# A change to a kernel

A Trainium2 kernel in raw Bass. Each change is traced through the code before it is run; then its result is given, and at the end why.

## The inputs

From the reference program:

~~~python
kernel_name = 'mk_adaln_ffn_d4_seqx_r8_4fa4eb'
~~~

The reference program's inputs, by name, type and shape:

~~~text
x: float32 [64, 32, 512]
cond_128: float32 [64, 128]
fside_S_0: float32 [32]
L0_cond_weight: float32 [32, 8, 9]
L0_cond_c_weight: float32 [32, 128]
L0_ffn_W_org: float32 [512, 512]
L0_ffn_lora_down: float32 [8, 512, 64]
L0_ffn_lora_up: float32 [8, 64, 512]
L0_ffn_lora_keys: float32 [8, 128]
L0_ffn_Wq: float32 [128, 512]
L1_cond_W0: float32 [128, 128]
L1_cond_b0: float32 [128]
L1_cond_W1: float32 [128, 128]
L1_cond_b1: float32 [128]
L1_cond_W2: float32 [128, 8]
L1_cond_b2: float32 [8]
L1_cond_weight: float32 [8, 32, 32, 1]
L1_cond_bias_k: float32 [8, 32]
L1_ffn_A_w: float32 [512, 512]
L1_ffn_B_w: float32 [512, 512]
L1_ffn_Wq_w: float32 [16, 512]
L1_ffn_keys: float32 [64, 16]
L2_cond_weight: float32 [32, 8, 9]
L2_cond_c_weight: float32 [32, 128]
L2_ffn_W: float32 [512, 512]
L2_ffn_b: float32 [512]
L2_ffn_A: float32 [512, 32]
L2_ffn_Bmat: float32 [32, 512]
L2_ffn_LiMEs: float32 [8, 32]
L3_cond_W0: float32 [128, 128]
L3_cond_b0: float32 [128]
L3_cond_W1: float32 [128, 128]
L3_cond_b1: float32 [128]
L3_cond_W2: float32 [128, 8]
L3_cond_b2: float32 [8]
L3_cond_weight: float32 [8, 32, 32, 1]
L3_cond_bias_k: float32 [8, 32]
L3_ffn_W: float32 [512, 512]
L3_ffn_bias: float32 [512]
L3_ffn_A: float32 [16, 16, 512]
L3_ffn_Bf: float32 [16, 512, 16]
L3_ffn_coeffs: float32 [16]
L3_ffn_scales: float32 [16]
~~~

## The kernel

This version passes the check below. Parts that the changes do not touch are left out, as marked.

~~~python
from contextlib import ExitStack
import concourse.bass as bass
from concourse import mybir
ALU = mybir.AluOpType
ACT = mybir.ActivationFunctionType
AX = mybir.AxisListType
F32 = mybir.dt.float32
F32R = mybir.dt.float32r
P = 128
B, S, D = 64, 32, 512
R, M = 4, 128
TB = P // S
NT = B // TB
G = 4
NG = NT // G
GB = G * TB
CG = 4
CO = S // CG
E0 = 8
K1 = 8
# ... lines 21 to 33 left out
C_IDENT, C_BLK, C_FSIDE, C_MB, C_MW2, C_MB2, C_KEYS0, C_LIMES, C_SB, C_E3, C_LO, C_ALL = \
    columns(P, TB, 1, 4, 2 * K1, 2 * K1, E0, ZS, 1, 4, 2)
S_COND, S_CTX, S_MW, S_WQ0, S_SLICE, S_ALL = columns(B, 2 * P, 4 * P, D, R * SLICES)
T_A2T, T_LIMEST, T_WQ1, T_KEYS1, T_MBK, T_ALL = columns(D, E2, D, E1, 2 * S)
def build(nc, t_in, out, scratch, scratch_agg, scratch_bias):
    ctx = ExitStack()
    with ctx:
        def sb(name, shape, dt=F32):
            return ctx.enter_context(nc.sbuf_tensor(name, shape, dt))
# ... lines 43 to 45 left out
        WA = [[sb(f"wa{j}_{h}", [P, 4, D], F32R) for h in ("hi", "lo")] for j in range(3)]
        WB_at = -(-nc.sbuf_base // 32) * 32
        WB = [[sb(f"wb{j}_{h}", [P, 4, D], F32R) for h in ("hi", "lo")] for j in range(2)]
        worg, lora_dn, lora_up = WA
# ... lines 50 to 52 left out
        ST = [sb(f"st_{h}", [P, G, D], F32R) for h in ("hi", "lo")]
        def over(name, shape, at, room_at, room, dt=F32):
            size = 4
            for n in shape[1:]:
                size *= n
            assert at + size <= room
            return nc.alloc_sbuf_tensor_at(name, shape, dt, offset=room_at + at)
        def over_wb(name, shape, at):
            return over(name, shape, at, WB_at, 4 * 4 * D * 4)
        def over_st(name, shape, at):
            return over(name, shape, at, ST_at, 2 * G * D * 4)
        def over_up(name, shape, at, dt=F32):
            return over(name, shape, WA_ROOM + at, WA_at, 3 * WA_ROOM // 2, dt)
# ... lines 66 to 72 stand in the diff
        w2T = over_wb("w2T", [E2, NG, G * P], 8 * KB)
        zp = over_wb("zp", [ZS, NG, G * P], 16 * KB)
        w3_raw = over_wb("w3_raw", [P, 4, D], 24 * KB)
        setup = over_st("setup", [P, S_ALL], 0)
        setup32 = over_st("setup32", [Z2, T_ALL], 7 * KB)
        hid = over_st("hid", [P, 2, 2, B], 14 * KB + 512)
        a3_raw = over_st("a3_raw", [P, 2, D], 0)
        b3_raw = over_st("b3_raw", [P, 2, D], 4 * KB)
        b3_scaled = over_st("b3_scaled", [P, 2, D], 8 * KB)
        bmat = over_st("bmat", [ZS + 2, D], 12 * KB)
        bmat_t = over_st("bmat_t", [ZS + 2, D], 14 * KB)
        g1, g2, ge, gate = (over_up(n, [P, G, E1], j * KB) for j, n in enumerate(("g1", "g2", "ge", "gate")))
        scT = over_up("scT", [P, G * P], 4 * KB)
        sc1 = over_up("sc1", [P, G, E1], 14 * KB)
        sl_ring = over_up("sl_ring", [SLICES, G * P], 6 * KB)
        lg = over_up("lg", [P, 8, NT, E2], 8 * KB)
        anc = over_up("anc", [P, NT, 2 * E2], 12 * KB)
        ltop = over_up("ltop", [P, NT, 8], 13 * KB)
        x = sb("x", [P, NT, D])
        raw_org = x[:, NT - G:NT, :]
        F = sb("F", [P, G, D])
        YB_at = [-(-nc.sbuf_base // 32) * 32]
        YB = [[sb(f"y{j}_{h}", [P, R, G * P], F32R) for h in ("hi", "lo")] for j in range(2)]
        Y = YB[0]
        y_all = sb("y_all", [P, R, G * P])
        xf_at = -(-nc.sbuf_base // 32) * 32
        xf = sb("xf", [P, G, TB, M + 2])
        ZP = over("zp_r", [ZS + 2, G * P], 0, xf_at, G * D * 4, F32R)
# ... lines 101 to 106 stand in the diff
        stage = sb("stage", [P, 2, D])
        cst = sb("cst", [P, C_ALL])
        ident = cst[:, C_IDENT:C_IDENT + P]
        ones = sb("ones", [P, P])
        ctx_b = sb("ctx_b", [P, 2, CG, B])
        bias_t = sb("bias_t", [P, 2, B])
        kq0 = sb("kq0", [P, R, E0])
        KQ1 = sb("kq1", [P, R, 2 * E1], F32R)
        SLW = [sb(f"slice_{h}", [P, R, SLICES], F32R) for h in ("hi", "lo")]
        bias3 = sb("bias3", [P, D])
        act_table = sb("act_table", [1, 1])
        att_nm = sb("att_nm", [B, 2])
# ... lines 119 to 126 stand in the diff
        sc_s = sb("sc_s", [GB, 1])
        sc_r = sb("sc_r", [GB, 1])
        coef = sb("coef", [P, 4, GB])
        top = sb("top", [P, G, 2, 8])
        g_nm = sb("g_nm", [P, G])
        g_s = sb("g_s", [P, G])
        g_r = sb("g_r", [P, G])
        sl_top = sb("sl_top", [P, NG])
        sl_diag = sb("sl_diag", [P, NG * 2 * E2])
        amax_all = sb("amax_all", [P, 2])
        ascale = sb("ascale", [P, 2])
        arecip = sb("arecip", [P, 2])
        lgs = sb("lgs", [P, 4, NT])
        e3w = sb("e3w", [P, 2])
        pb = [ctx.enter_context(nc.psum_tensor(f"bank{i}", [P, D], F32)) for i in range(8)]
        NAMES = """cst_in setup_in setup2_in kernels_in conv0_in conv2_in org_in dn_in up_in x_in stage_in w2s_in
# ... lines 143 to 149 stand in the diff
            stage_hi stage_lo
            sct_ps sct_sb sc1_ps sc1_sb top_a took_a top_b took_b top_neg gate_exp gate_sum gate_ready
            z_ps zg_f zt_ps zt_hi zt_lo
            sl_ps sl_sb z2_sb anc_ps anc_sb sl_top sl_diag max_ps max_all anc_eps anc_inv
            lg_step lg_exp lg_sig w_ready wT_ps wT_sb pm_ps zp_ready zp_hi zp_lo ones2_set bm_hi bm_lo bm_m bm_ready delta_ps delta_new
            e3_ready b3_ready w3_ps w3_f w3_hi w3_lo""".split()
        s = {n: sem(n) for n in NAMES}
        block = ctx.enter_context(nc.Block())
        def upto(layer, i, t):
            return G * i + (layer * NT + t + 1)
# ... lines 160 to 163 left out
        def agg_bank(j, h):
            return (2 + h, 3 * h)[j]
# ... lines 166 to 174 left out
            return x[:, bass.ds(i * G + t, 1), :].rearrange("p a n -> p (a n)")
        def y_of(layer, i):
            return YB[i % 2] if layer >= 2 else Y
        @block.sync
        def _(sp):
            sp.dma_start(stage[:, 0, 0:3 * P], t_in["conv0"]).then_inc(s["conv0_in"], 16)
            xh_dram = t_in["x"].rearrange("(n b) i r m -> n (i r) b m", b=TB)
            for t in range(G):
                if t == G // 2:
                    sp.dma_start(raw_org, t_in["worg"]).then_inc(s["org_in"], 16)
# ... lines 185 to 191 stand in the diff
            a1_dram = t_in["a1"].rearrange("p (c n) -> p c n", c=4)
            b1_dram = t_in["b1"].rearrange("p (c n) -> p c n", c=4)
            x_tok = t_in["x"].rearrange("(n b) i r m -> (b i) n (r m)", b=TB)
            for i in range(NG):
                if i == NG - 1:
                    sp.wait_ge(s["org_lo"], 4)
                sp.dma_start(x[:, G * i:G * i + G, :], x_tok[:, G * i:G * i + G, :]).then_inc(s["x_in"], 16)
            def next_xhat(i):
                sp.wait_ge(s["y_ps"], upto(0, i, G - 1))
                for t in range(G):
# ... lines 202 to 215 left out
            agg_dram = scratch_agg.rearrange("j (n b) (i o) -> j (b i) n o", b=TB, o=S)
# ... lines 217 to 224 left out
            w2_dram = t_in["w2"].rearrange("p (c n) -> p c n", c=4)
# ... lines 226 to 242 left out
            sp.dma_start(a3_raw[:, :, :], t_in["a3"]).then_inc(s["b3_in"], 16)
            sp.dma_start(b3_raw[:, :, :], t_in["b3"]).then_inc(s["b3_in"], 16)
            sp.dma_start(w3_raw[:, :, :], t_in["w3"]).then_inc(s["b3_in"], 16)
            sp.dma_start(bmat[:, :], t_in["bmat"]).then_inc(s["b3_in"], 16)
            sp.dma_start(bias3[:, :], t_in["bias3"].broadcast_to((P, D))).then_inc(s["b3_in"], 16)
# ... lines 248 to 262 left out
        def _(act):
            copy = nc.scalar.activation
            act.dma_start(setup[:, 0:S_WQ0], t_in["setup"][:, 0:S_WQ0]).then_inc(s["setup_in"], 16)
            act.dma_start(cst[:, :], t_in["cst"]).then_inc(s["cst_in"], 16)
            act.wait_ge(s["ones_set"], 1)
            nc.scalar.activation(act_table[:, :], ones[0:1, 0:1], ACT.Gelu).then_inc(s["gelu_table"], 1)
            def conv_y_hi(layer, i, r):
                act.wait_ge(s["y_turned"], upto(layer // 2, i, CG - 1))
                y_hi = Y[0] if layer == 0 else y_of(layer, i)[0]
                copy(y_hi[:, r, :], y_all[:, r, :], ACT.Copy).then_inc(s["y_hi"], 1)
            def first_y_hi(r, half):
                part = slice(half * G * P // 2, (half + 1) * G * P // 2)
                act.wait_ge(s["y_turned"] if half else s["y0_turned"], CG)
                copy(Y[0][:, r, part], y_all[:, r, part], ACT.Copy).then_inc(s["y_hi"] if half else s["y0_hi"], 1)
            def gelu(k):
                for j in range(2):
                    act.wait_ge(s["hid_ps"], 2 * k + 2)
                    copy(hid[:, j, k, :], pb[6][:, (2 * k + j) * B:(2 * k + j + 1) * B], ACT.Gelu,
                         bias=cst[:, C_MB + 2 * j + k:C_MB + 2 * j + k + 1]).then_inc(s["hid_sb"], 1)
            def raw_hi(j, raw, c):
                copy(WA[j][0][:, c], raw[:, c, :], ACT.Copy).then_inc(s["raw_hi"], 1)
            def exp0_of(i):
                act.wait_ge(s["sc0_max"], i + 1)
                copy(sc_e[:, :], pb[0][0:GB, 0:E0], ACT.Exp, bias=sc_nm[:, 0:1], accum_out=sc_s[:, 0:1]).then_inc(s["sc0_exp"], 1)
            def coef_copy(i):
                act.wait_ge(s["coef_ps"], i + 1)
                copy(coef[:, :, :], pb[1][:, 0:4 * GB].rearrange("p (c b) -> p c b", c=4), ACT.Copy).then_inc(s["coef_sb"], 1)
            def h_hi(i):
                for c in range(4):
                    act.wait_ge(s["h_f"], 4 * i + (c + 1))
                    copy(ST[0][:, c], F[:, c], ACT.Copy).then_inc(s["h_hi"], 1)
            def stage_hi(dst, i, slot):
                copy(dst[:, bass.ds(i, 1), :].rearrange("p a n -> p (a n)"), stage[:, slot], ACT.Copy).then_inc(s["stage_hi"], 1)
            def stage1_hi(i):
                act.wait_ge(s["stage_in"], 32 * i + 32)
# ... lines 298 to 315 stand in the diff
            act.wait_ge(s["tables_ps"], 3)
            copy(kq0[:, :, :], pb[0][:, 0:R * E0].rearrange("p (r e) -> p r e", r=R), ACT.Copy,
                 scale=1.0 / (S * float(P) ** 0.5)).then_inc(s["kq0_sb"], 1)
            slices = setup[:, S_SLICE:S_ALL].rearrange("p (r e) -> p r e", r=R)
            copy(slices[:, :, ZS:ZS + E2], pb[0][:, R * E0:R * (E0 + E2)].rearrange("p (r e) -> p r e", r=R), ACT.Copy)\
                .then_inc(s["delta_slice_sb"], 1)
# ... lines 322 to 328 stand in the diff
            exp0_of(0)
            act.wait_ge(s["bias_ps"], 1)
            copy(bias_t[:, :, :], pb[1][:, 4 * B:6 * B].rearrange("p (j n) -> p j n", j=2), ACT.Copy).then_inc(s["bias_sb"], 1)
            for h in range(2):
                agg_copy(0, h)
            coef_copy(0)
            for h in range(2):
                agg_copy(1, h)
            act.wait_ge(s["up_in"], 16)
            for c in range(4):
                raw_hi(2, raw_up, c)
            act.wait_ge(s["delta_slice_sb"], 1)
            copy(SLW[0][:, :, :], slices, ACT.Copy).then_inc(s["slice_w_hi"], 1)
# ... lines 342 to 349 left out
            def slice_copy(i):
                act.wait_ge(s["sl_ps"], i + 1)
                copy(sl_ring[ZS:SLICES, :].rearrange("p (j two) -> p j two", two=2),
                     pb[0][ZS:SLICES, :].rearrange("p (j two) -> p j two", two=2)[:, :, 1:2].broadcast_to((2 * E2, G * P // 2, 2)),
# ... lines 354 to 360 left out
            def mix_y(layer, i):
                act.wait_ge(s["bias_sb"], 1)
                for b in range(dve_banks(layer), TB):
# ... lines 364 to 366 left out
                    for t in range(G):
                        batch = (i * G + t) * TB + b
                        last = copy(F[:, b, t * P:(t + 1) * P], pb[b][:, t * P:(t + 1) * P], ACT.Identity,
                                    bias=bias_t[:, layer // 2, batch:batch + 1])
                    last.then_inc(s["mix_f_act"], 1)
            def mix_y_hi(layer, i):
                act.wait_ge(s["mix_turned"], upto(layer // 2, i, TB - 1))
                for r in range(R):
                    copy(y_of(layer, i)[0][:, r, :], y_all[:, r, :], ACT.Copy).then_inc(s["y_hi"], 1)
            mix_y(1, 0)
            mix_y_hi(1, 0)
            for i in range(NG):
                act.wait_ge(s["sct_ps"], i + 1)
                for h in range(2):
                    half = slice(h * G * P // 2, (h + 1) * G * P // 2)
                    copy(scT[:, half], pb[0][:, half], ACT.Copy).then_inc(s["sct_sb"], 1)
                for t in range(G):
                    act.wait_ge(s["top_neg"], i + 1)
                    copy(ge[:, t], sc1[:, t], ACT.Exp, bias=g_nm[:, t:t + 1]).then_inc(s["gate_exp"], 1)
                act.wait_ge(s["w2s_in"], 16 * i + 16)
                stage_hi(w2[0], i, 0)
                for t in range(G):
                    act.wait_ge(s["zt_ps"], G * i + (t + 1))
                    copy(ST[0][:, t], pb[t][:, :], ACT.Copy).then_inc(s["zt_hi"], 1)
# ... lines 391 to 404 left out
            copy(BM[:, :], bmat[:, :], ACT.Copy).then_inc(s["bm_hi"], 1)
            act.wait_ge(s["lg_step"], 4)
            copy(lg[:, 3], lg[:, 2], ACT.Exp).then_inc(s["lg_exp"], 1)
            act.wait_ge(s["lg_step"], 8)
            copy(lg[:, 6], lg[:, 5], ACT.Exp, scale=-2.0).then_inc(s["lg_sig"], 1)
            def mix_w_sb(i):
                act.wait_ge(s["wT_ps"], i + 1)
                copy(w2T[:, i], pb[mix_bank(i)][0:E2, :], ACT.Copy).then_inc(s["wT_sb"], 1)
            def zp_hi(i):
# ... lines 414 to 416 left out
                copy(ZP[0:ZS, :], zp[:, i], ACT.Copy).then_inc(s["zp_hi"], 1)
            def w3_hi(c):
                act.wait_ge(s["w3_f"], c + 1)
                copy(w3[0][:, c], w3_raw[:, c], ACT.Copy).then_inc(s["w3_hi"], 1)
# ... lines 421 to 438 left out
        def _(pool):
            for j in range(CG):
                per_row = t_in["cst"][j * CO:(j + 1) * CO, C_FSIDE:C_FSIDE + 1].unsqueeze(0).broadcast_to((P // CO, CO, 1))
                pool.dma_start(fside[:, j:j + 1], per_row, allow_slow_non_contiguous=True).then_inc(s["fside_in"], 16)
            def lo(dst, v, hi):
                return nc.gpsimd.tensor_tensor(dst, v, hi.bitcast(F32), ALU.subtract)
            def raw_lo(j, raw, c):
                pool.wait_ge(s["raw_hi"], 4 * j + c + 1)
                lo(WA[j][1][:, c], raw[:, c, :], WA[j][0][:, c]).then_inc(s["raw_lo"], 1)
            def h_lo(i):
                for c in range(4):
                    pool.wait_ge(s["h_hi"], 4 * i + (c + 1))
                    lo(ST[1][:, c], F[:, c], ST[0][:, c]).then_inc(s["h_lo"], 1)
            def stage_lo(w, i, slot, n):
# ... lines 453 to 461 stand in the diff
                raw_lo(2, raw_up, c)
            h_lo(0)
            for j, w in enumerate((a1, b1)):
                stage_lo(w, 0, j, j + 1)
            with pool.Fori(1, NG) as i:
                h_lo(i)
                for j, w in enumerate((a1, b1)):
                    stage_lo(w, i, j, 2 * i + (j + 1))
            with pool.Fori(0, NG) as i:
                stage_lo(w2, i, 0, i + (2 * NG + 1))
# ... lines 472 to 475 left out
            lo(BM[2 * Z2:ZS, :], bmat[2 * Z2:ZS, :], BM[2 * Z2:ZS, :]).then_inc(s["bm_lo"], 1)
# ... lines 477 to 481 left out
            for c in range(4):
                pool.wait_ge(s["w3_hi"], c + 1)
                lo(w3[1][:, c], w3_raw[:, c], w3[0][:, c]).then_inc(s["w3_lo"], 1)
# ... lines 485 to 487 left out
                add_bias(i)
        @block.vector
        def _(dve):
            tt, stt, ts = nc.vector.tensor_tensor, nc.vector.scalar_tensor_tensor, nc.vector.tensor_scalar
            nc.vector.memset(ones[:, :], 1.0).then_inc(s["ones_set"], 1)
            nc.vector.memset(KQ1[:, :, :].bitcast(F32), 0.0).then_inc(s["kq1_zero"], 1)
            def conv_w_by_group(k):
                for j in range(CG):
                    rows = slice(32 * j, 32 * j + 32)
                    nc.vector.tensor_copy(conv_w[k][rows, :, :].rearrange("p d (r o) -> p d r o", r=R),
# ... lines 498 to 503 stand in the diff
                   ctx_b[:, layer // 2, j, bass.ds(i * GB, GB)].unsqueeze(2).broadcast_to((P, GB, S)),
                   ALU.add).then_inc(s["y_f"], 1)
            def conv_turn(layer, i, j):
                dve.wait_ge(s["y_f"], upto(layer // 2, i, j))
                nc.vector.transpose(y_all.rearrange("p r (n j o) -> p j n r o", n=GB, j=CG)[:, j], F[:, j]).then_inc(s["y_turned"], 1)
            def conv_y_lo(layer, i, r):
                dve.wait_ge(s["y_hi"], upto(layer, i, r))
                y_hi, y_lo = Y if layer == 0 else y_of(layer, i)
                tt(y_lo[:, r, :], y_all[:, r, :], y_hi[:, r, :].bitcast(F32), ALU.subtract).then_inc(s["y_lo"], 1)
            def sum_rows(r):
                nc.vector.reduce_sum(ysum[:, r, :], y_all[:, r, :].rearrange("p (n o) -> p n o", n=GB), AX.X).then_inc(s["ysum_done"], 1)
            def add_to_x(layer, i, t, scale=None):
# ... lines 516 to 519 left out
                if scale:
                    stt(xt, pb[4 + t][:, :], scale, xt, ALU.mult, ALU.add).then_inc(s["x_new"], 1)
                else:
                    tt(xt, pb[4 + t][:, :], xt, ALU.add).then_inc(s["x_new"], 1)
            def softmax0(i):
# ... lines 525 to 529 left out
                ts(sc_p[:, :, :], sc_e[:, :].unsqueeze(2).broadcast_to((GB, E0, 64)), sc_r[:, 0:1], None, ALU.mult).then_inc(s["coef_p"], 1)
            def experts0(i):
                dve.wait_ge(s["coef_sb"], i + 1)
                for c in range(4):
                    dve.wait_ge(s["h_ps"], 4 * i + (c + 1))
                    tt(F[:, c].rearrange("p (b o) -> p b o", b=GB), pb[(c + 2) % 4][:, :].rearrange("p (b o) -> p b o", b=GB),
                       coef[:, c, :].unsqueeze(2).broadcast_to((P, GB, S)), ALU.mult).then_inc(s["h_f"], 1)
# ... lines 537 to 548 left out
            tt(ctx_b[:, :, :, :], pb[7][:, :].rearrange("p (k j n) -> p k j n", k=2, j=CG),
               fside[:, :].unsqueeze(1).unsqueeze(3).broadcast_to((P, 2, CG, B)), ALU.add).then_inc(s["ctx_ready"], 1)
            dve.wait_ge(s["ctx_ready"], 1)
            HB = GB // 2
            def first_y(j, half):
                part = slice(half * G * P // 2, (half + 1) * G * P // 2)
                dve.wait_ge(s["y_ps"] if half else s["y0_ps"], j + 1)
                tt(F[:, j, part].rearrange("p (n m) -> p n m", n=HB), pb[j][:, part].rearrange("p (n m) -> p n m", n=HB),
                   ctx_b[:, 0, j, half * HB:(half + 1) * HB].unsqueeze(2).broadcast_to((P, HB, S)),
                   ALU.add).then_inc(s["y_f"] if half else s["y0_f"], 1)
            def first_turn(j, half):
                part = slice(half * G * P // 2, (half + 1) * G * P // 2)
                dve.wait_ge(s["y_f"] if half else s["y0_f"], j + 1)
                nc.vector.transpose(y_all[:, :, part].rearrange("p r (n j o) -> p j n r o", n=HB, j=CG)[:, j], F[:, j, part])\
                    .then_inc(s["y_turned"] if half else s["y0_turned"], 1)
            def first_y_lo(r, half):
                part = slice(half * G * P // 2, (half + 1) * G * P // 2)
# ... lines 566 to 578 stand in the diff
            for j in range(2):
                nc.vector.reduce_max(att_nm[:, j:j + 1], pb[6][0:B, 4 * B + j * K1:4 * B + (j + 1) * K1], AX.X, negate=True)\
                    .then_inc(s["att_max"], 1)
            for j in range(2):
                dve.wait_ge(s["att_exp"], j + 1)
# ... lines 584 to 593 stand in the diff
               ALU.subtract).then_inc(s["slice_w_lo"], 1)
            dve.wait_ge(s["conv2_in"], 16)
            conv_w_by_group(1)
            tt(e3w[:, :], cst[:, C_E3:C_E3 + 2], cst[:, C_E3 + 2:C_E3 + 4], ALU.mult).then_inc(s["e3_ready"], 1)
            experts0(0)
            dve.wait_ge(s["x_in"], 16 * NG)
            with dve.Fori(1, NG) as i:
                conv0_y_next(i - 1)
                for j in range(CG):
                    conv_turn(0, i, j)
# ... lines 604 to 615 left out
            def mix_y(layer, i):
                dve.wait_ge(s["bias_sb"], 1)
                for b in range(dve_banks(layer)):
# ... lines 619 to 621 left out
                    tt(F[:, b].rearrange("p (t n) -> p t n", t=G), pb[b][:, :].rearrange("p (t n) -> p t n", t=G),
                       bias_t[:, layer // 2, i * GB:(i + 1) * GB].rearrange("p (t b) -> p t b", t=G)[:, :, b:b + 1]
                       .broadcast_to((P, G, P)), ALU.add).then_inc(s["mix_f_dve"], 1)
# ... lines 625 to 632 left out
            def mix_y_lo(layer, i):
                y_hi, y_lo = y_of(layer, i)
                for r in range(R):
                    dve.wait_ge(s["y_hi"], upto(layer, i, r))
                    tt(y_lo[:, r, :], y_all[:, r, :], y_hi[:, r, :].bitcast(F32), ALU.subtract).then_inc(s["y_lo"], 1)
# ... lines 638 to 644 left out
            def layer1(i):
                group_no = i + 1
                tile_no = [G * i + (t + 1) for t in range(G)]
                def zt_lo(t):
                    dve.wait_ge(s["zt_hi"], tile_no[t])
                    tt(ST[1][:, t], pb[t][:, :], ST[0][:, t].bitcast(F32), ALU.subtract).then_inc(s["zt_lo"], 1)
# ... lines 651 to 657 left out
                ts(g_nm[:, :].unsqueeze(2), top[:, :, 0, 0:1], -1.0, None, ALU.mult).then_inc(s["top_neg"], 1)
# ... lines 659 to 669 left out
                for t in range(G):
                    dve.wait_ge(s["gate_exp"], tile_no[t])
                    stt(gate[:, t], g2[:, t], TAKEN, ge[:, t], ALU.is_equal, ALU.mult, accum_out=g_s[:, t:t + 1])\
# ... lines 673 to 676 left out
                for t in range(G):
# ... lines 678 to 680 left out
                    stt(F[:, t].rearrange("p (e r) -> p e r", e=E1), pb[4 + t][:, :].rearrange("p (e r) -> p e r", e=E1),
                        g_r[:, t:t + 1], gate[:, t].unsqueeze(2).broadcast_to((P, E1, RANK1)), ALU.mult, ALU.mult)\
# ... lines 683 to 705 left out
            def spread_max():
                dve.wait_ge(s["sl_top"], NG)
                tt(sl_diag[ZS:SLICES, :].rearrange("p (i e) -> p i e", i=NG),
                   cst[ZS:SLICES, ZS:SLICES].unsqueeze(1).broadcast_to((2 * E2, NG, 2 * E2)),
                   sl_top[ZS:SLICES, :].unsqueeze(2).broadcast_to((2 * E2, NG, 2 * E2)), ALU.mult).then_inc(s["sl_diag"], 1)
            def split_b():
                ts(bmat_t[ZS:ZS + 2, :], BM[ZS:ZS + 2, :].bitcast(F32), cst[ZS:ZS + 2, C_LO:C_LO + 1], None, ALU.mult).then_inc(s["bm_m"], 1)
                dve.wait_ge(s["bm_m"], 1)
                stt(BM[ZS:ZS + 2, :], bmat[ZS:ZS + 2, :], cst[ZS:ZS + 2, C_LO + 1:C_LO + 2], bmat_t[ZS:ZS + 2, :], ALU.mult, ALU.add)\
                    .then_inc(s["bm_ready"], 1)
            def slices(i):
                dve.wait_ge(s["sl_ps"], i + 1)
                ts(z2[:, i * (G * P):(i + 1) * (G * P)], pb[0][0:ZS, :], 1.0, None, ALU.mult).then_inc(s["z2_sb"], 1)
# ... lines 719 to 768 left out
            for c in range(2):
                ts(b3_scaled[:, c], b3_raw[:, c], e3w[:, c:c + 1], None, ALU.mult).then_inc(s["b3_ready"], 1)
# ... lines 771 to 778 left out
            ts(ascale[:, :], amax_all[:, :], EPS, 2.0, ALU.max, ALU.mult).then_inc(s["anc_eps"], 1)
# ... lines 780 to 788 left out
            def per_tile(v):
                return v.unsqueeze(2).broadcast_to((P, NT, E2))
            def w3_sum(c):
                dve.wait_ge(s["w3_ps"], c + 1)
                tt(w3_raw[:, c], pb[w3_bank(c)][:, :], w3_raw[:, c], ALU.add).then_inc(s["w3_f"], 1)
            then(ts(lg[:, 0], anc[:, :, 0:E2], arecip[:, 0:1], None, ALU.mult))
            then(stt(lg[:, 1], anc[:, :, E2:2 * E2], arecip[:, 1:2], lg[:, 0], ALU.mult, ALU.add))
            then(nc.vector.reduce_max(lgs[:, 0], lg[:, 1], AX.X))
            then(tt(lg[:, 2], lg[:, 1], per_tile(lgs[:, 0]), ALU.subtract))
# ... lines 798 to 801 left out
            then(tt(lg[:, 4], lg[:, 3], per_tile(lgs[:, 2]), ALU.mult))
# ... lines 803 to 806 left out
            then(tt(lg[:, 5], lg[:, 4], ltop[:, :, 1:2].broadcast_to((P, NT, E2)), ALU.subtract))
            w3_sum(1)
            dve.wait_ge(s["lg_sig"], 1)
            then(ts(lg[:, 5], lg[:, 6], 1.0, None, ALU.add))
            then(nc.vector.reciprocal(lg[:, 6], lg[:, 5]))
            then(tt(lg[:, 7], lg[:, 4], lg[:, 6], ALU.mult))
            then(nc.vector.reduce_sum(lgs[:, 1], lg[:, 7], AX.X))
            then(ts(lgs[:, 2], lgs[:, 1], 1e-9, None, ALU.add))
            then(nc.vector.reciprocal(lgs[:, 3], lgs[:, 2]))
            tt(lg[:, 0], lg[:, 7], per_tile(lgs[:, 3]), ALU.mult).then_inc(s["w_ready"], 1)
            def scale_z(i):
                dve.wait_ge(s["pm_ps"], i + 1)
                stt(zp[:, i], pb[limes_bank(i)][0:ZS, :], 0.5, z2[:, i * G * P:(i + 1) * G * P], ALU.mult, ALU.mult).then_inc(s["zp_ready"], 1)
            def zp_lo(i):
                dve.wait_ge(s["zp_hi"], i + 1)
                tt(ZP[Z2:2 * Z2, :], zp[Z2:2 * Z2, i], ZP[Z2:2 * Z2, :].bitcast(F32), ALU.subtract).then_inc(s["zp_lo"], 1)
            def add_delta(i, t):
                dve.wait_ge(s["delta_ps"], G * i + (t + 1))
                xt = x_tile(i, t)
                tt(xt, pb[t][:, :], xt, ALU.add).then_inc(s["delta_new"], 1)
# ... lines 827 to 862 left out
        def _(pe):
            mm = nc.tensor.matmul
            def mm3(out, lh, ll, rh, rl, first, last):
                mm(out, lh, rh, start=first, stop=False, skip_group_check=True)
                mm(out, lh, rl, start=False, stop=False, skip_group_check=True)
                return mm(out, ll, rh, start=False, stop=last, skip_group_check=True)
            def conv(layer, i):
                w = conv_w[layer // 2]
                for d in range(3):
                    for j in range(CG):
                        rows = slice(32 * j, 32 * j + 32)
                        for q in range(M // 32):
                            last = mm(pb[j][32 * q:32 * q + 32, :].rearrange("p (t b m) -> p t b m", t=G, b=TB), w[rows, d, :],
                                      xf[rows, :, :, d + 32 * q:d + 32 * q + 32], start=(d == 0), stop=(d == 2),
                                      tile_position=(32 * j, 32 * q), skip_group_check=True)
                        if d == 2:
                            last.then_inc(s["y_ps"], 1)
            def first_conv(half):
                w, t0 = conv_w[0], half * G // 2
                for d in range(3):
                    for j in range(CG):
                        rows = slice(32 * j, 32 * j + 32)
                        for q in range(M // 32):
                            last = mm(pb[j][32 * q:32 * q + 32, half * G * P // 2:(half + 1) * G * P // 2]
                                      .rearrange("p (t b m) -> p t b m", t=G // 2, b=TB), w[rows, d, :],
                                      xf[rows, t0:t0 + G // 2, :, d + 32 * q:d + 32 * q + 32], start=(d == 0), stop=(d == 2),
                                      tile_position=(32 * j, 32 * q), skip_group_check=True)
                        if d == 2:
                            last.then_inc(s["y_ps"] if half else s["y0_ps"], 1)
# ... lines 892 to 902 left out
            def scores0(i):
                pe.wait_ge(s["ysum_done"], upto(0, i, G - 1))
                for r in range(R):
                    last = mm(pb[0][0:GB, 0:E0], ysum[:, r, :], kq0[:, r, :], start=(r == 0), stop=(r == R - 1), skip_group_check=True)
# ... lines 907 to 943 left out
            for _ in range(WARM_UP):
                mm(pb[3][:, :], KQ1[:, 0, :], KQ1[:, :, :].rearrange("p r e -> p (r e)"), start=True, stop=True)
            pe.wait_ge(s["setup_in"], 16)
            condT = setup[:, S_COND:S_COND + B]
            pe.wait_ge(s["ctx_w"], 2)
            for k in range(2):
                for j in range(CG):
                    at = k * CG + j
                    for q in range(M // 32):
                        last = mm(pb[7][32 * q:32 * q + 32, at * B:(at + 1) * B], ctx_w[:, k, j, :],
                                  condT, start=(at == 0), stop=True, tile_position=(0, 32 * q), skip_group_check=True)
            last.then_inc(s["ctx_ps"], 1)
            def hidden(k):
                for j in range(2):
# ... lines 958 to 964 stand in the diff
                        last = mm(pb[0][:, r * E0:(r + 1) * E0], setup[:, S_WQ0 + r * M:S_WQ0 + (r + 1) * M], cst[:, C_KEYS0:C_KEYS0 + E0],
                                  start=(r == 0), stop=True, skip_group_check=True)
                    elif part == 1:
                        last = mm(pb[0][:, 32 + r * E2:32 + (r + 1) * E2], setup32[:, T_A2T + r * M:T_A2T + (r + 1) * M],
                                  setup32[:, T_LIMEST:T_LIMEST + E2], start=False, stop=True, skip_group_check=True)
                    else:
                        last = mm(pb[0][:, 64 + r * E1:64 + (r + 1) * E1], setup32[0:16, T_WQ1 + r * M:T_WQ1 + (r + 1) * M],
                                  setup32[0:16, T_KEYS1:T_KEYS1 + E1], start=False, stop=True, skip_group_check=True)
                last.then_inc(s["tables_ps"], 1)
            pe.wait_ge(s["conv_w"], CG)
# ... lines 975 to 982 stand in the diff
            pe.wait_ge(s["y0_f"], CG)
            first_conv(1)
            def first_from_y(t, r):
                pe.wait_ge(s["y_hi"] if t >= G // 2 else s["y0_hi"], r + 1)
                pe.wait_ge(s["y_lo"] if t >= G // 2 else s["y0_lo"], r + 1)
                mm3(pb[4 + t][:, :], Y[0][:, r, t * P:(t + 1) * P], Y[1][:, r, t * P:(t + 1) * P],
                    worg[0][:, r, :], worg[1][:, r, :], r == 0, False)
            for r in range(R):
                pe.wait_ge(s["org_lo"], r + 1)
                first_from_y(0, r)
            pe.wait_ge(s["cst_in"], 16)
# ... lines 994 to 999 stand in the diff
            pe.wait_ge(s["ones_set"], 1)
            for j in range(2):
                att_ps = pb[6][0:B, 4 * B + j * K1:4 * B + (j + 1) * K1]
                mm(att_ps, hid[:, j, 1, :], cst[:, C_MW2 + j * K1:C_MW2 + (j + 1) * K1], start=(j == 0), stop=False, skip_group_check=True)
                last = mm(att_ps, ones[0:1, 0:B], cst[0:1, C_MB2 + j * K1:C_MB2 + (j + 1) * K1], start=False, stop=True, skip_group_check=True)
            last.then_inc(s["att_ps"], 1)
            tables(1)
            pe.wait_ge(s["ctx_ready"], 1)
            for r in range(R):
                first_from_y(3, r)
                if r == 1:
                    tables(2)
            pe.wait_ge(s["att_max"], 2)
            pe.wait_ge(s["att_exp"], 2)
# ... lines 1014 to 1020 stand in the diff
            pe.wait_ge(s["delta_slice_sb"], 1)
# ... lines 1022 to 1039 stand in the diff
            pe.wait_ge(s["raw_lo"], 4)
            pe.wait_ge(s["coef_p"], 1)
            coefficients0(0)
            pe.wait_ge(s["sc0_exp"], 1)
            pe.wait_ge(s["agg_sb"], 2)
            mix_kernels(1)
            h0_part(0)
            pe.wait_ge(s["agg_sb"], 4)
            h0_part(1)
            h0_part(2)
# ... lines 1050 to 1053 left out
            def layer0(i):
                for t in range(G - 1):
                    bank_read(0, i, t)
                    from_y(0, i, t, worg, last_group=False)
                scores0(i)
                bank_read(0, i, G - 1)
                from_y(0, i, 3, worg, last_group=False, phases=range(R - 1))
                pe.wait_ge(s["coef_p"], i + 1)
                from_y(0, i, 3, worg, last_group=False, phases=range(R - 1, R))
# ... lines 1063 to 1068 left out
            def mix(layer, i):
                for t in range(G):
                    for b in range(TB):
                        rows = slice(S * b, S * b + S)
                        for q in range(M // 32):
                            last = mm(pb[b][32 * q:32 * q + 32, t * P:(t + 1) * P].rearrange("p (r m) -> p r m", r=R),
                                      agg[rows, i * G + t, :],
                                      x[rows, i * G + t, :].rearrange("p (r q m) -> p q r m", r=R, q=M // 32)[:, q],
                                      start=True, stop=True, tile_position=(S * b, 32 * q), skip_group_check=True)
# ... lines 1078 to 1087 left out
            def turn_z(i, t):
                pe.wait_ge(s["zg_f"], G * i + (t + 1))
                for c in range(4):
                    last = nc.tensor.transpose(pb[t][:, c * P:(c + 1) * P], F[:, t, c * P:(c + 1) * P], ident)
                last.then_inc(s["zt_ps"], 1)
            pe.wait_ge(s["stage_lo"], 2 * NG)
            def layer1(i):
                bank_read(1, i, 0)
                from_y(1, i, 0, a1).then_inc(s["z_ps"], 1)
                for r in range(R):
                    mm(pb[0][:, :], KQ1[:, r, :], Y[0][:, r, :], start=(r == 0), stop=False, skip_group_check=True)
                    last = mm(pb[0][:, :], KQ1[:, r, :], Y[1][:, r, :], start=False, stop=(r == R - 1), skip_group_check=True)
# ... lines 1100 to 1102 left out
                for t in range(G):
                    if t % 2 == 0:
                        pe.wait_ge(s["sct_sb"], 2 * i + (t // 2 + 1))
                    last = nc.tensor.transpose(pb[1][:, t * P:(t + 1) * P], scT[:, t * P:(t + 1) * P], ident)
# ... lines 1107 to 1192 left out
            mm(pb[2][:, 0:NG * 2 * E2], ones[ZS:SLICES, :], sl_diag[ZS:SLICES, :], start=True, stop=True).then_inc(s["max_ps"], 1)
            apply_w2(2, 1, phases=range(3, 4))
            def merge_w3(c):
                for k in range(2):
                    last = mm(pb[w3_bank(c)][:, :], a3_raw[:, k, c * M:(c + 1) * M], b3_scaled[:, k, :], start=(k == 0), stop=(k == 1))
# ... lines 1198 to 1205 left out
            def turn_w(i):
                for t in range(G):
                    last = nc.tensor.transpose(pb[mix_bank(i)][0:E2, t * P:(t + 1) * P], lg[:, 0, G * i + t], ident)
                last.then_inc(s["wT_ps"], 1)
            def mix_limes(i):
                pe.wait_ge(s["wT_sb"], i + 1)
                mm(pb[limes_bank(i)][0:ZS, :], cst[0:E2, C_LIMES:C_LIMES + ZS], w2T[:, i, :], start=True, stop=True).then_inc(s["pm_ps"], 1)
            def deltas(i):
                pe.wait_ge(s["zp_hi"], i + 1)
                pe.wait_ge(s["zp_lo"], i + 1)
                for t in range(G):
                    mm(pb[t][:, :], ZP[:, t * P:(t + 1) * P], BM[:, :], start=True, stop=True).then_inc(s["delta_ps"], 1)
# ... lines 1218 to 1269 left out
def kernel(**inputs):
# ... lines 1271 to 1275 left out
    def dec(w):
        return w.reshape(*w.shape[:-1], M, R).swapaxes(-1, -2).reshape(w.shape)
    def chunks(w):
        return w.reshape(w.shape[0] // P, P, -1).swapaxes(0, 1)
    def banded(w):
        per = w.shape[1]
        out = np.zeros((S, R, 3, R, S), np.float32)
        for d in range(3):
            for rp in range(R):
                for r in range(R):
                    k = R * (d - 1) + rp - r + 4
                    if 0 <= k < w.shape[2]:
                        for g in range(S // per):
                            out[g * per:(g + 1) * per, rp, d, r, g * per:(g + 1) * per] = w[g * per:(g + 1) * per, :, k].T
        return out.reshape(P, 3 * P)
    def pack(rows, width, *parts):
        out = np.zeros((rows, width), np.float32)
        for at, v in parts:
            v = v.reshape(v.shape[0], -1)
            out[:v.shape[0], at:at + v.shape[1]] = v
# ... lines 1296 to 1302 left out
    cst = pack(P, C_ALL,
               (C_IDENT, np.eye(P)),
               (C_BLK, row[:, None] // S == np.arange(TB)),
# ... lines 1306 to 1329 left out
    arrays = {
# ... lines 1331 to 1333 left out
        "kernels": np.stack([a(f"{n}_cond_weight")[..., 0].transpose(0, 2, 1).reshape(K1, S * S) for n in two], 1),
        "x": a("x").reshape(B, S, M, R).transpose(0, 1, 3, 2),
        "conv0": banded(a("L0_cond_weight")),
        "conv2": banded(a("L2_cond_weight")),
        "worg": rows_dec(dec(a("L0_ffn_W_org").T)),
        "lora_dn": rows_dec(a("L0_ffn_lora_down").transpose(1, 0, 2).reshape(D, D)),
        "lora_up": chunks(dec(a("L0_ffn_lora_up").reshape(D, D))),
# ... lines 1341 to 1345 left out
        "a3": chunks(dec(a("L3_ffn_A").reshape(256, D))),
        "b3": chunks(dec(a("L3_ffn_Bf").transpose(0, 2, 1).reshape(256, D))),
# ... lines 1348 to 1351 left out
    t_in = {n: nc.dram_tensor(f"in_{n}", v.shape, mybir.dt.from_np(v.dtype), kind="ExternalInput").ap()
            for n, v in arrays.items()}
    out = nc.dram_tensor("out_x", (B, S, R, M), F32, kind="ExternalOutput").ap()
    scratch = nc.dram_tensor("scratch_x", (B, S, R, M), F32).ap()
    scratch_agg = nc.dram_tensor("scratch_agg", (2, B, S * S), F32).ap()
    scratch_bias = nc.dram_tensor("scratch_bias", (2, B, S), F32).ap()
    build(nc, t_in, out, scratch, scratch_agg, scratch_bias)
    res = run_bass_kernel_spmd(nc, [{f"in_{n}": v for n, v in arrays.items()}], core_ids=[0])
    got = res.results[0]["out_x"]
    return np.ascontiguousarray(got.transpose(0, 1, 3, 2).reshape(B, S, D))
~~~

## The check

Each version is built for the chip and then run in the instruction-level simulator with its race detector on. The run must end, and the outputs must be finite and agree with the reference within bounds. A version can fail by a data race, a semaphore race, a deadlock, NaN or inf, wrong values, a read of memory that it has not written, or a refusal by the build. The simulator fills memory that was never written with NaN and refuses most reads of bytes that still belong to an earlier tile. The race detector takes semaphore waits and drains, with what follows from them, as order. Queue order serves between TensorE's matmuls and transposes, except in the row-tile case below; on another engine it does not order a compute instruction's write after an earlier compute instruction's read, whatever the distance. It also counts as data races, when nothing orders them, two engines on one PSUM bank and 32-partition quadrant, reads included; two matmuls from different row tiles of one tiling mode into one bank and quadrant; and two Pool instructions in which different Q7 cores both read or both write the same 16 partitions, the cores being counted from each operand's start partition. A wait on an engine's compute instruction covers its earlier compute instructions. Most reads of SBUF or PSUM bytes last written under another tensor's name are refused, padding included.

## Change 1, to the kernel above

~~~diff
--- before.py
+++ after.py
@@ -66,7 +66,8 @@
         KB = 1024
         WA_ROOM = 2 * 2 * 4 * D * 4
         raw_dn = over_wb("raw_dn", [P, 4, D], 0)
-        kernels = over_wb("kernels", [K1, 2, S * S], 8 * KB)
+        KS = 64 + K1
+        kernels = over_wb("kernels", [KS, 2, S * S], 8 * KB)
         agg_out = over_wb("agg_out", [B, 2, S * S], 16 * KB)
         raw_up = over_wb("raw_up", [P, 4, D], 24 * KB)
         z2 = over_wb("z2", [ZS, NT * P], 0)
@@ -101,6 +102,11 @@
         BM = over("bmat_r", [ZS + 2, D], 2 * KB, xf_at, G * D * 4, F32R)
         conv_w = [sb(f"conv{j}", [P, 3, R * CO]) for j in range(2)]
         ctx_w = over("ctx_w", [P, 2, CG, R * CO], 2 * 4 * G * P * R, YB_at[0], 4 * 4 * G * P * R)
+        def over_y1(name, shape, at, dt=F32):
+            return over(name, shape, 2 * 4 * G * P * R + at, YB_at[0], 4 * 4 * G * P * R, dt)
+        kern_r = over_y1("kern_r", [KS, 2, S * S], 8 * KB, F32R)
+        att = over_y1("att", [B, 2, 96], 4 * KB)
+        attR = over_y1("att_r3", [KS, 2, B], 5 * KB, F32R)
         fside = sb("fside", [P, CG])
         agg = sb("agg", [P, NT, S])
         sc_p = sb("sc_p", [GB, E0, 64])
@@ -119,8 +125,7 @@
         att_e = sb("att_e", [B, 2, K1])
         att_s = sb("att_s", [B, 2])
         att_r = sb("att_r", [B, 2])
-        att = sb("att", [B, 2, K1])
-        attT = sb("attT", [K1, 2, B])
+        attT = sb("attT", [KS, 2, B])
         ysum = sb("ysum", [P, R, GB])
         sc_nm = sb("sc_nm", [GB, 1])
         sc_e = sb("sc_e", [GB, E0])
@@ -143,7 +148,7 @@
             agg_stored agg_in out_done spill_done b3_in
             ones_set border_set kq1_zero conv_w ctx_w ctx_ps ctx_ready xf_in fside_in
             tables_ps kq0_sb kq1_hi kq1_lo delta_slice_sb slice_w_hi slice_w_lo bias3_added gelu_table
-            hid_ps hid_sb att_ps att_max att_exp att_inv att_ready attT_ps attT_sb
+            hid_ps hid_sb att_ps att_max att_exp att_inv att_ready attT_ps attT_sb att_zero kern_zero kern_hi kern_lo att_hi att_lo
             bias_ps bias_sb agg_ps agg_sb org_lo raw_hi raw_lo
             xf0_in y0_ps y0_f y0_turned y0_hi y0_lo y_ps y_f y_turned mix_f_act mix_f_dve mix_turned y_hi y_lo ysum_done
             sc0_ps sc0_max sc0_exp sc0_inv coef_p coef_ps coef_sb h_ps h_f h_hi h_lo ff_ps x_new
@@ -185,7 +190,9 @@
                 sp.dma_start(xf[:, t, :, 1:M + 1], xh_dram[t]).then_inc(s["xf_in"] if t >= G // 2 else s["xf0_in"], 16)
             sp.dma_start(setup[:, S_WQ0:S_ALL], t_in["setup"][:, S_WQ0:S_ALL]).then_inc(s["setup2_in"], 16)
             sp.dma_start(setup32[:, :], t_in["setup32"]).then_inc(s["setup2_in"], 16)
-            sp.dma_start(kernels[:, :, :], t_in["kernels"]).then_inc(s["kernels_in"], 16)
+            sp.wait_ge(s["kern_zero"], 1)
+            for k in range(3):
+                sp.dma_start(kernels[32 * k:32 * k + K1, :, :], t_in["kernels"]).then_inc(s["kernels_in"], 16)
             sp.dma_start(stage[:, 1, 0:3 * P], t_in["conv2"]).then_inc(s["conv2_in"], 16)
             sp.dma_start(raw_dn[:, :, :], t_in["lora_dn"]).then_inc(s["dn_in"], 16)
             sp.dma_start(raw_up[:, :, :], t_in["lora_up"]).then_inc(s["up_in"], 16)
@@ -298,18 +305,23 @@
                 stage_hi(a1[0], i, 0)
                 stage_hi(b1[0], i, 1)
             act.wait_ge(s["cst_in"], 16)
-            gelu(0)
-            gelu(1)
             act.wait_ge(s["org_in"], 16)
             for c in range(4):
                 raw_hi(0, raw_org, c)
-            for half in range(2):
-                for r in range(R):
-                    first_y_hi(r, half)
+            for r in range(R):
+                first_y_hi(r, 0)
+            gelu(0)
+            gelu(1)
+            for r in range(R):
+                first_y_hi(r, 1)
             for j in range(2):
                 act.wait_ge(s["att_max"], 2)
                 copy(att_e[:, j, :], pb[6][0:B, 4 * B + j * K1:4 * B + (j + 1) * K1], ACT.Exp, bias=att_nm[:, j:j + 1],
                      accum_out=att_s[:, j:j + 1]).then_inc(s["att_exp"], 1)
+            act.wait_ge(s["kernels_in"], 48)
+            for j in range(2):
+                for h in range(2):
+                    copy(kern_r[:, j, h * D:(h + 1) * D], kernels[:, j, h * D:(h + 1) * D], ACT.Copy).then_inc(s["kern_hi"], 1)
             act.wait_ge(s["dn_in"], 16)
             for c in range(4):
                 raw_hi(1, raw_dn, c)
@@ -322,7 +334,8 @@
             act.wait_ge(s["kq1_zero"], 1)
             copy(KQ1[:, :, 0:E1], pb[0][:, 64:64 + R * E1].rearrange("p (r e) -> p r e", r=R), ACT.Copy).then_inc(s["kq1_hi"], 1)
             act.wait_ge(s["attT_ps"], 1)
-            copy(attT[:, :, :], pb[1][0:K1, 0:2 * B].rearrange("p (j b) -> p j b", j=2), ACT.Copy).then_inc(s["attT_sb"], 1)
+            copy(attT[:, :, :], pb[1][0:KS, 0:2 * B].rearrange("p (j b) -> p j b", j=2), ACT.Copy).then_inc(s["attT_sb"], 1)
+            copy(attR[:, :, :], pb[1][0:KS, 0:2 * B].rearrange("p (j b) -> p j b", j=2), ACT.Copy).then_inc(s["att_hi"], 1)
             def agg_copy(j, h):
                 act.wait_ge(s["agg_ps"], 2 * j + h + 1)
                 copy(agg_out[:, j, h * D:(h + 1) * D], pb[agg_bank(j, h)][0:B, :], ACT.Copy).then_inc(s["agg_sb"], 1)
@@ -453,9 +466,13 @@
                 pool.wait_ge(s["stage_hi"], n)
                 lo(w[1][:, bass.ds(i, 1), :].rearrange("p a n -> p (a n)"), stage[:, slot],
                    w[0][:, bass.ds(i, 1), :].rearrange("p a n -> p (a n)")).then_inc(s["stage_lo"], 1)
-            for c in range(4):
-                pool.wait_ge(s["raw_hi"], c + 1)
-                lo(worg[1][:, c], raw_org[:, c, :], worg[0][:, c]).then_inc(s["org_lo"], 1)
+            nc.gpsimd.memset(kernels[:, :, :], 0.0).then_inc(s["kern_zero"], 1)
+            for j in range(2):
+                for h in range(2):
+                    pool.wait_ge(s["kern_hi"], 2 * j + h + 1)
+                    part = slice(h * D, (h + 1) * D)
+                    lo(kern_r[64:KS, j, part], kernels[64:KS, j, part], kern_r[64:KS, j, part]).then_inc(s["kern_lo"], 1)
+            pool.wait_ge(s["kern_lo"], 4)
             for c in range(4):
                 raw_lo(1, raw_dn, c)
             for c in range(4):
@@ -498,6 +515,7 @@
                                           stage[rows, k, 0:3 * P].rearrange("p (d r o) -> p d r o", d=3, r=R)[:, :, :, j * CO:(j + 1) * CO])\
                         .then_inc(s["conv_w"], 1)
             nc.vector.memset(xf[:, :, :, 0:M + 2:M + 1], 0.0).then_inc(s["border_set"], 1)
+            nc.vector.memset(att[:, :, :], 0.0).then_inc(s["att_zero"], 1)
             def conv_y(layer, i, j):
                 dve.wait_ge(s["y_ps"], upto(layer, i, j))
                 tt(F[:, j].rearrange("p (n m) -> p n m", n=GB), pb[j][:, :].rearrange("p (n m) -> p n m", n=GB),
@@ -566,13 +584,21 @@
                 dve.wait_ge(s["y_hi"] if half else s["y0_hi"], r + 1)
                 tt(Y[1][:, r, part], y_all[:, r, part], Y[0][:, r, part].bitcast(F32), ALU.subtract)\
                     .then_inc(s["y_lo"] if half else s["y0_lo"], 1)
+            def org_lo(c):
+                dve.wait_ge(s["raw_hi"], c + 1)
+                tt(worg[1][:, c], raw_org[:, c, :], worg[0][:, c].bitcast(F32), ALU.subtract).then_inc(s["org_lo"], 1)
             for half in range(2):
                 for j in range(CG):
                     first_y(j, half)
                 for j in range(CG):
                     first_turn(j, half)
+                if half == 0:
+                    org_lo(0)
                 for r in range(R):
                     first_y_lo(r, half)
+                    if half == 0 and r < R - 1:
+                        org_lo(r + 1)
+            dve.wait_ge(s["att_zero"], 1)
             for r in range(R):
                 sum_rows(r)
             dve.wait_ge(s["att_ps"], 1)
@@ -584,10 +610,14 @@
                 nc.vector.reciprocal(att_r[:, j:j + 1], att_s[:, j:j + 1]).then_inc(s["att_inv"], 1)
             for j in range(2):
                 dve.wait_ge(s["att_inv"], j + 1)
-                ts(att[:, j, :], att_e[:, j, :], att_r[:, j:j + 1], None, ALU.mult).then_inc(s["att_ready"], 1)
+                ts(att[:, j, :].rearrange("b (k e) -> b k e", k=3)[:, :, 0:K1], att_e[:, j, :].unsqueeze(1).broadcast_to((B, 3, K1)),
+                   att_r[:, j:j + 1], None, ALU.mult).then_inc(s["att_ready"], 1)
             dve.wait_ge(s["kq1_hi"], 1)
             tt(KQ1[:, :, E1:2 * E1], pb[0][:, 64:64 + R * E1].rearrange("p (r e) -> p r e", r=R), KQ1[:, :, 0:E1].bitcast(F32),
                ALU.subtract).then_inc(s["kq1_lo"], 1)
+            dve.wait_ge(s["attT_sb"], 1)
+            dve.wait_ge(s["att_hi"], 1)
+            tt(attR[32:32 + K1, :, :], attT[32:32 + K1, :, :], attR[32:32 + K1, :, :].bitcast(F32), ALU.subtract).then_inc(s["att_lo"], 1)
             softmax0(0)
             dve.wait_ge(s["slice_w_hi"], 1)
             tt(SLW[1][:, :, :], setup[:, S_SLICE:S_ALL].rearrange("p (r e) -> p r e", r=R), SLW[0][:, :, :].bitcast(F32),
@@ -958,7 +988,6 @@
                     w = S_MW + (2 * j + k) * P
                     mm(pb[6][:, (2 * k + j) * B:(2 * k + j + 1) * B], setup[:, w:w + P], condT if k == 0 else hid[:, j, 0, :],
                        start=(j == 0), stop=True, skip_group_check=True).then_inc(s["hid_ps"], 1)
-            hidden(0)
             def tables(part):
                 for r in range(R):
                     if part == 0:
@@ -975,8 +1004,7 @@
             pe.wait_ge(s["border_set"], 1)
             pe.wait_ge(s["xf0_in"], 16 * (G // 2))
             first_conv(0)
-            pe.wait_ge(s["hid_sb"], 2)
-            hidden(1)
+            hidden(0)
             for _ in range(KEEP_UP):
                 mm(pb[4][:, :], KQ1[:, 0, :], KQ1[:, :, :].rearrange("p r e -> p (r e)"), start=True, stop=True)
             pe.wait_ge(s["xf_in"], xf_bytes(0, 0))
@@ -994,6 +1022,8 @@
             pe.wait_ge(s["setup2_in"], 32)
             pe.wait_ge(s["y_f"], 1)
             tables(0)
+            pe.wait_ge(s["hid_sb"], 2)
+            hidden(1)
             for r in range(R):
                 first_from_y(1, r)
             pe.wait_ge(s["hid_sb"], 4)
@@ -1014,7 +1044,7 @@
             first_from_y(2, 0)
             pe.wait_ge(s["att_ready"], 2)
             for j in range(2):
-                last = nc.tensor.transpose(pb[1][0:K1, j * B:(j + 1) * B], att[:, j, :], ident[0:B, 0:B])
+                last = nc.tensor.transpose(pb[1][0:KS, j * B:(j + 1) * B], att[:, j, 0:KS], ident[0:B, 0:B])
             last.then_inc(s["attT_ps"], 1)
             first_from_y(2, 1)
             pe.wait_ge(s["kq0_sb"], 1)
@@ -1022,18 +1052,19 @@
             pe.wait_ge(s["kq1_lo"], 1)
             scores0(0)
             first_from_y(2, 2)
-            pe.wait_ge(s["kernels_in"], 16)
             pe.wait_ge(s["attT_sb"], 1)
             for j in range(2):
                 for q in range(M // 32):
                     last = mm(pb[1][32 * q:32 * q + 32, (4 + j) * B:(5 + j) * B], setup32[0:K1, T_MBK + j * S:T_MBK + (j + 1) * S],
-                              attT[:, j, :], start=(j == 0), stop=True, tile_position=(0, 32 * q), skip_group_check=True)
+                              attT[0:K1, j, :], start=(j == 0), stop=True, tile_position=(0, 32 * q), skip_group_check=True)
             last.then_inc(s["bias_ps"], 1)
             def mix_kernels(j):
                 for h in range(2):
-                    mm(pb[agg_bank(j, h)][0:B, :], attT[:, j, :], kernels[:, j, h * D:(h + 1) * D], start=True, stop=True)\
+                    mm(pb[agg_bank(j, h)][0:B, :], attR[:, j, :], kern_r[:, j, h * D:(h + 1) * D], start=True, stop=True)\
                         .then_inc(s["agg_ps"], 1)
             pe.wait_ge(s["y_f"], CG)
+            pe.wait_ge(s["kern_lo"], 4)
+            pe.wait_ge(s["att_lo"], 1)
             mix_kernels(0)
             first_from_y(2, 3)
             pe.wait_ge(s["bias_sb"], 1)
~~~

### Trace

1. Hunks in diff order.
- `kernels` grows from 8 to KS = 72 rows, at 8 KB of WB.
- New `kern_r`, `att` and `attR` overlay YB[1]; `attT` grows to 72 rows.
- New semaphores: att_zero, kern_zero, kern_hi, kern_lo, att_hi, att_lo.
- SP waits kern_zero, then three DMAs raise kernels_in to 48.
- ACT: the gelus move between the two halves of `first_y_hi`; four kern_hi copies; `attT` copy widened to `pb[1][0:72]`; a second copy of the same bank into `attR`.
- Pool: memset of `kernels` and four `lo` on rows 64:72; org_lo leaves Pool.
- DVE: memset of `att`, `org_lo(c)`, triple write of `att`, subtraction on `attR[32:40]`.
- PE: `hidden(0)` and `hidden(1)` move later; transposes give 72 rows; the kernels_in wait becomes kern_lo and att_lo waits before `mix_kernels(0)`.

2. Space. One y tensor is 4·512·4 = 8 KB per partition, so YB is 32 KB and YB[1] begins at 16 KB. `kern_r` takes 2·1024·4 = 8 KB at 16+8 = 24 KB, ending at exactly 32768, and `assert at + size <= room` holds. `att` (768 B) fills 4096..4864 of YB[1] and `attR` (512 B) fills 5120..5632. `ctx_w` lies in YB[0]. `y_of` returns `YB[i % 2]` only for layer >= 2, so Y1 proper comes much later. No overlap.

3. Arithmetic. `att` viewed as k=3 blocks of 32 holds weights in columns 0:8, 32:40 and 64:72, with zeros elsewhere. Transposed, `attT` has the weights in rows 0:8, 32:40, 64:72. `attR` becomes hi, lo, hi after the DVE subtraction on 32:40. `kern_r` is hi, hi, lo after the Pool subtraction on 64:72. Rows between are zero on both sides. The K=72 matmul sums hi·hi + lo·hi + hi·lo, which is the three-pass product. Values agree in form.

4. First writers. Is any row of `kernels` unwritten when ACT copies all 72? Pool's `memset(kernels[:, :, :], 0.0)` raises kern_zero, SP waits for it, and ACT waits `kernels_in` 48 = 3·16, the full count of all three DMAs. `att` is memset whole; DVE waits att_zero before `sum_rows`, ahead of the strided write. The transposes wait att_ready 2. All bytes are written under their own names.

5. Does moving the gelus form a cycle? ACT runs raw_hi(0), `first_y_hi(r, 0)`, gelu(0), gelu(1), `first_y_hi(r, 1)`. gelu(0) needs hid_ps 2, from `hidden(0)` after `first_conv(0)`. gelu(1) needs hid_ps 4, from `hidden(1)`, which PE reaches after `first_from_y(0, r)` (org_lo 4, y0_hi 4, y0_lo 4), `tables(0)` (setup2_in, y_f 1) and hid_sb 2. DVE gives org_lo(0), then y_lo(0), org_lo(1), and so on to org_lo(3), all in half 0 and needing only raw_hi and y0_hi, which ACT issues earlier. y_f comes from `first_conv(1)`, which needs y0_f 4 and xf_in. There is no cycle. SP's wait `org_lo` 4 still follows the readers of `raw_org`, since each org_lo waited on raw_hi.

6. Other chains. Pool waits kern_hi 1..4 in the order ACT raises them, then raw_hi as before. DVE's wait for att_hi sits after kq1_lo; ACT reaches att_hi after kq1_hi and attT_ps, and attT_ps needs only att_ready, which is earlier on DVE. PE waits kq1_lo, also earlier on DVE than that wait. These all resolve.

7. Operand legality. The new `tt` on DVE has both SBUF inputs starting at partition 32, one quadrant. Pool's `lo` has all operands at 64 and none in PSUM. `pb[1][0:72]` covers quadrants 0, 1 and 2; two transposes fill columns 0:128. Nothing refused is visible.

8. Bank 1 around the new copy. ACT runs, in this order:
`copy(attT[:, :, :], pb[1][0:KS, 0:2 * B]...).then_inc(s["attT_sb"], 1)`
`copy(attR[:, :, :], pb[1][0:KS, 0:2 * B]...).then_inc(s["att_hi"], 1)`.
PE waits `pe.wait_ge(s["attT_sb"], 1)` and then writes `pb[1][32 * q:32 * q + 32, (4 + j) * B:(5 + j) * B]` for q = 0..3. The semaphore attT_sb reaches 1 when the first copy ends. The second copy then reads bank 1, quadrants 0, 1 and 2, while PE may write columns 256..384 of the same bank in those quadrants. Is anything else holding PE back?

9. PE's waits between the transposes and the bias matmuls are those of `first_from_y(2, 1)` and `first_from_y(2, 2)` (y_hi, y_lo), kq0_sb, delta_slice_sb, kq1_lo, ysum_done and attT_sb. kq0_sb, delta_slice_sb and kq1_hi come from ACT instructions before both copies; kq1_lo comes from DVE before its att_hi wait. None implies att_hi. The first wait that does, `pe.wait_ge(s["att_lo"], 1)`, stands after `last.then_inc(s["bias_ps"], 1)`, just before `mix_kernels(0)`. Disjoint columns do not help: the Trainium skill's PSUM page says two engines in one bank and quadrant collide even at disjoint columns of the bank, with corrupt reads. The order is missing on every schedule.

10. Remaining places. `mix_kernels(0)` goes to banks 2 and 3 after att_lo 1 and kern_lo 4, so both its operands are complete. Bias matmuls read `attT[0:K1]`, covered by attT_sb. `mix_kernels(1)` comes later in the PE stream, under the same waits.

11. Weighing. Overlays, values, waits on the kernel rows and the reordered gelus hold. The one fault is the second ACT read of bank 1, unordered against the bias matmuls, which were guarded only for a single reader. The race detector counts it whatever the timing, ahead of any comparison of outputs. The forecast is a data race on PSUM bank 1.

Verdict before the run: it fails with a data race (chance of passing: 4 in 100).

### Result

The version failed with a data race.

~~~text
PsumBankConflict: PSUM bank conflict (core 0): PE WRITE(bank1) and the earlier Activation READ(bank1) both use PSUM bank 1, partitions 0-31, and nothing orders them: the earlier instruction is Activation instruction #34 and engine PE is only synchronized with Activation instructions through #33.
Prior Instruction I-443 : ACT Activation out=[dt.float32r@att_r3_80_set:[[128, 72], [1, 128]]] in=[dt.float32@bank1_set:[[512, 72], [1, 128]], 0, 1, 0] func=ActivationFunctionType.Copy  update:S[att_hi]++1
Current Instruction I-2293 :  PE Matmult wait:S[attT_sb]>=1 out=[dt.float32@bank1_set+256:[[512, 32], [1, 64]]] in=[dt.float32@attT_set:[[128, 8], [1, 64]], dt.float32@setup32_58_set+1096:[[1160, 8], [1, 32]]] start_tensor_calc=True stop_tensor_calc=True tile_size=(32, 32) tile_position=(0, 0) 
~~~

## Trying a fix

Steps 8 and 9 found this fault. Activation #34 (I-443) is the `att_hi` copy's read of bank 1; PE, through `attT_sb`, is synchronized only through #33, yet I-2293 writes column 256. PE must also wait for `att_hi`, directly before the bias matmuls.

~~~diff
--- before.py
+++ after.py
@@ -1054,4 +1054,5 @@
             first_from_y(2, 2)
             pe.wait_ge(s["attT_sb"], 1)
+            pe.wait_ge(s["att_hi"], 1)
             for j in range(2):
                 for q in range(M // 32):
~~~

Waiting for `att_hi` to reach 1 puts both ACT reads of bank 1 before the first bias matmul. ACT issues that copy directly after the `attT_sb` copy, with no wait between them, so no cycle arises. No space or count changes. The remaining risk is a second fault hidden by this stop, such as one in the overlays on YB[1] or in left-out lines; the printed orders and values suggest a pass. Chance of passing: 85 in 100.

The patched version passed the check.

The pass confirms that with `att_hi` awaited, bank 1 is ordered and no further fault stops the simulator; the patched version was not run on a chip. The patch cures the fault. It gives up only the overlap of the second copy with the bias matmuls, which the rule forbids, and it keeps every line of the change. No other printed place is seen to need the same mend.

## Why change 1 failed

The deciding rule is in the task's check and in the Trainium skill's PSUM page: two engines may not use one bank and quadrant at once, disjoint columns included. Before the change one copy read bank 1 there, so `attT_sb` covered the reader.

The page measured `PSUM_COLLISION` and mostly wrong read data when such accesses overlap, so on a chip the failing version can end in that error or with wrong data when the two accesses overlap in time; it was not run on one.

The trace in hindsight. Steps 8 and 9 decided it, and both hold. One statement of step 2 is false: `ctx_w` is placed at `2 * 4 * G * P * R`, which is 16 KB into YB, so it lies in YB[1], bytes 0 to 1024, and not in YB[0]. Its end is below `att` at 4096, so the step's conclusion of no overlap stands. The pass of the patched version, which keeps all the lines of the change and adds one wait, settles for the simulator the doubts of steps 2 to 7 on overlays, values, first writers, wait cycles and operands.

To carry over. When a change adds a second reader of a PSUM bank after the instruction whose semaphore released the bank, check that every later access by another engine to that bank and quadrant is ordered after the added reader too, by a wait on it or by what follows from other waits, even where the columns differ.
